# A change to a kernel

A Trainium2 kernel in raw Bass. Each change is traced through the code before it is run; then its result is given, and at the end why.

## The inputs

The reference program's inputs, by name, type and shape:

~~~text
L0_attn_x: float32 [4, 512, 512]
L0_attn_Wq: float32 [512, 2048]
L0_attn_Wk: float32 [512, 2048]
L0_attn_Wv: float32 [512, 2048]
L0_attn_Wa: float32 [512, 2048]
L0_attn_ba: float32 [2048]
L0_attn_Wb: float32 [512, 16]
L0_attn_bb: float32 [16]
L0_attn_Wg: float32 [512, 2048]
L0_attn_Wo: float32 [2048, 512]
L0_attn_cqw: float32 [2048, 1, 4]
L0_attn_cqb: float32 [2048]
L0_attn_ckw: float32 [2048, 1, 4]
L0_attn_ckb: float32 [2048]
L0_attn_cvw: float32 [2048, 1, 4]
L0_attn_cvb: float32 [2048]
L0_attn_ln_w: float32 [128]
L0_attn_ln_b: float32 [128]
L0_ffn_W_up: float32 [2048, 512]
L0_ffn_W_gate: float32 [2048, 512]
L0_ffn_W_down: float32 [512, 2048]
~~~

## The kernel

This version passes the check below. Parts that the changes do not touch are left out, as marked.

~~~python
import numpy as np
import concourse.bass as bass
from concourse import mybir
from contextlib import ExitStack
F32 = mybir.dt.float32
F32R = mybir.dt.float32r
ALU = mybir.AluOpType
ACT = mybir.ActivationFunctionType
AX = mybir.AxisListType
P = 128
B, S, HID = 4, 512, 512
NH, DV, KW = 16, 128, 4
E = 2048
HB = NH * B
CH = 32
NCH = S // CH
BL = 8
NBL = CH // BL
PAIRS = BL * (BL - 1) // 2
KT = HID // P
TOK = B * S
CT = B * CH
# ... lines 23 to 30 left out
    def sb(self, name, shape, dt=F32):
        return self.ctx.enter_context(self.nc.sbuf_tensor(f"{self.phase}_{name}", shape, dt))
    def ps(self, name):
        return self.ctx.enter_context(self.nc.psum_tensor(f"{self.phase}_{name}", [P, 512], F32))
    def sem(self, name):
        return self.ctx.enter_context(self.nc.semaphore(f"{self.phase}_{name}"))
# ... lines 37 to 41 left out
def projections(nc, x, w_mats, ba, wb, bb, conv_w, conv_b, scr):
    with ExitStack() as ctx:
# ... lines 44 to 55 left out
        outs = {n: m.sb(f"o_{n}", [P, NCH, B, CH]) for n in ("q", "k", "ng", "vt", "A", "g")}
        r_out = m.sb("r_out", [P, 2, NCH, B, NBL])
# ... lines 58 to 65 left out
        s_x = [m.sem(f"x{i}") for i in range(4)]
# ... lines 67 to 74 left out
        s_w = [m.sem(f"w{i}") for i in range(5)]
# ... lines 76 to 86 left out
        s_ng = m.sem("ng")
# ... lines 88 to 90 left out
        s_st = {n: m.sem(f"st_{n}") for n in ("q", "k", "ng", "vt", "A", "g", "r")}
# ... lines 92 to 94 left out
        st_dram = {n: scr[n].rearrange("n c h t -> c h n t") for n in outs}
        A, G = 3, 4
# ... lines 97 to 103 left out
        def _(sp):
            for i in range(NT):
                if i >= 4:
                    sp.wait_ge(s_xt, i - 3)
                sp.dma_start(x_in[:, i % 4, :, :], x_rows[i, :, :].rearrange("p (k d) -> p k d", k=KT)).then_inc(s_x[i % 4], 16)
# ... lines 109 to 118 left out
            for mat in range(5):
                sp.dma_start(w_in[:, mat, :, :], w_dram[mat][:, 0, :, :]).then_inc(s_w[mat], 16)
            sp.wait_ge(s_beta, B)
            for b in range(B):
                sp.dma_start(scr["beta"].rearrange("h (c b t) -> h b c t", b=B, t=CH)[:, b, :, :],
                             beta[:, b, :].rearrange("h (c t) -> h c t", t=CH)).then_inc(s_bst, 16)
            sp.wait_ge(s_bst, 16 * B)
            def weights(h):
                sp.wait_ge(s_wlo, 5 * h + 1)
                for mat in range(5):
                    sp.dma_start(w_in[:, mat, :, :], w_dram[mat][:, h, :, :]).then_inc(s_w[mat], 16)
            def head(h, first, left):
                if not first:
                    sp.wait_ge(s_st["ng"], 16 * h)
                sp.dma_start(outs["ng"][:, :, :, :].rearrange("p c b t -> p (c b t)"),
                             scr["beta"][h, :].partition_broadcast(P)).then_inc(s_bb, 16)
# ... lines 135 to 143 left out
                store("ng")
# ... lines 145 to 150 left out
                for i in range(2):
                    sp.dma_start(scr["r"].rearrange("i n c h b k -> i c h n (b k)")[i, :, h, :, :],
# ... lines 153 to 165 left out
        def _(pool):
# ... lines 167 to 171 left out
            at = lambda t, i: t[:, :, :].rearrange("p b (c n i) -> p i b c n", n=NBL, i=BL)[:, i]
# ... lines 173 to 177 left out
            def head(h, first):
                n = [0]
                def step(ins):
# ... lines 181 to 183 left out
                def mul(out, in0, in1, after=None):
                    if after:
                        pool.wait_ge(s_pr, N_PR * h + after)
                    return step(nc.gpsimd.tensor_tensor(out, in0, in1, ALU.mult))
# ... lines 188 to 193 left out
                step(nc.gpsimd.memset(to(tI, mid), 1.0))
                step(nc.gpsimd.tensor_copy(to(tI, mid - 1), at(av, mid - 1)))
# ... lines 196 to 198 left out
                step(nc.gpsimd.tensor_copy(to(tI, 5), at(ra, 4)))
# ... lines 200 to 202 left out
                step(nc.gpsimd.tensor_copy(to(tA, 2), at(ra, 3)))
                k = mul(to(tA, 0), to(tA, 1), at(ra, 1), k)
                step(nc.gpsimd.tensor_copy(to(tA, 4), at(av, 4)))
# ... lines 206 to 211 left out
                k = mul(rv[:, 0, :, 1:, 0:1], to(tA, 7)[:, :, :-1, NBL - 1:], to(tI, 0)[:, :, 1:, 0:1])
                for j in range(1, NBL):
                    before = rv[:, 1, :, :, j - 1:j] if j > 1 else rv[:, 0, :, :, 0:1]
                    k = mul(rv[:, 1, :, :, j:j + 1], before, rv[:, 0, :, :, j:j + 1], k)
                step(nc.gpsimd.tensor_copy(rv[:, 1, :, :, 0:1], rv[:, 0, :, :, 0:1]))
# ... lines 217 to 221 left out
        def _(act):
# ... lines 223 to 233 left out
            for mat in range(5):
                act.wait_ge(s_w[mat], 16)
# ... lines 236 to 238 left out
            def head(h, first, more):
                def split(mat):
                    if more:
                        act.wait_ge(s_w[mat], 16 * h + 32)
# ... lines 243 to 281 left out
        def _(pe):
            pe.wait_ge(s_id, 2)
            for i in range(NT):
                pe.wait_ge(s_x[i % 4], 16 * (i // 4 + 1))
# ... lines 286 to 322 left out
        def _(dve):
# ... lines 324 to 339 left out
            def scaled_v(h):
                dve.wait_ge(s_silu, 3 * h)
                dve.wait_ge(s_pr, N_PR * h)
                for b in range(B):
                    out = outs["vt"][:, :, b, :]
                    last = nc.vector.scalar_tensor_tensor(out=out, in0=tile(cv[2], b), scalar=float(DV) ** 0.5, in1=out,
                                                          op0=ALU.mult, op1=ALU.mult)
                last.then_inc(s_vt, 1)
            def head(h, first, more):
# ... lines 349 to 352 left out
                for mat in range(3):
# ... lines 354 to 363 left out
                    nc.vector.tensor_scalar(out, yy[:, :, KW - 1:], tap(KW - 1), bias, ALU.mult, ALU.add).then_inc(s_tap, 1)
                    for k in range(KW - 1):
                        dve.wait_ge(s_tap, 12 * h + KW * mat + k + 1)
                        nc.vector.scalar_tensor_tensor(out=out, in0=yy[:, :, k:k + S], scalar=tap(k), in1=out,
                                                       op0=ALU.mult, op1=ALU.add).then_inc(s_tap, 1)
# ... lines 369 to 371 left out
                for b in range(B):
                    dve.wait_ge(s_mm, TILES * h + PER_MAT * A + b + 1)
                    nc.vector.tensor_scalar(av[:, b, :], bank[PER_MAT * A + b][:, :], ba_sb[:, bass.ds(h, 1)], Z_MIN,
                                            ALU.add, ALU.max).then_inc(s_z, 1)
                split(A)
                dve.wait_ge(s_exp, h + 1)
                nc.vector.tensor_scalar(ra[:, :, :], ra[:, :, :], 1.0, None, ALU.add).then_inc(s_ra, 1)
                dve.wait_ge(s_ra, h + 1)
                dve.wait_ge(s_bb, 16 * h + 16)
                for b in range(B):
                    out = outs["ng"][:, :, b, :]
                    last = nc.vector.scalar_tensor_tensor(out=out, in0=tile(ra, b), scalar=-1.0 / DV, in1=out,
                                                          op0=ALU.mult, op1=ALU.mult)
                last.then_inc(s_ng, 1)
                split(G)
            head(0, True, True)
            with dve.Fori(1, NH - 1) as h:
                head(h, False, True)
            head(NH - 1, False, False)
            scaled_v(NH)
def recurrence(nc, scr):
    GR = HB // 4
    off = [sum(BL - 1 - i for i in range(j)) for j in range(BL)]
    HALF, QUART = HB // 2, HB // 4
    with ExitStack() as ctx:
        m = Mem(nc, ctx, "pb")
        kq = [m.sb(f"kq{i}", [P, 2, HB, CH]) for i in range(2)]
        ng = m.sb("ng", [P, HB, CH])
        rr = [m.sb(f"rr{i}", [P, 2, HB, NBL]) for i in range(2)]
        vt = m.sb("vt", [P, HB, CH])
        W = m.sb("W", [P, HB, CH])
        O = [m.sb(f"O{i}", [P, HB, CH]) for i in range(2)]
        X = m.sb("X", [P, HB, CH])
        XT = m.sb("XT", [P, GR, P])
        KTr = m.sb("KT", [P, GR, P])
        Gm = m.sb("Gm", [P, GR, 2, 4, CH])
        mask = m.sb("mask", [P, 2, 4, CH])
# ... lines 409 to 415 stand in the diff
        ps = [m.ps(f"ps{i}") for i in range(8)]
        psT, psD, wx = ps[0:2], ps[2:6], ps[6:8]
        w_of = [t[:, 0:HALF * BL].rearrange("p (h t) -> p h t", t=BL) for t in wx]
        x_of = [t[:, HALF * BL:2 * HALF * BL].rearrange("p (h t) -> p h t", t=BL) for t in wx]
        s_id = m.sem("id")
        s_mask = m.sem("mask")
        s_kq = [m.sem(f"kq{i}") for i in range(2)]
        s_ngl = m.sem("ngl")
        s_rl = [m.sem(f"rl{i}") for i in range(2)]
        s_vl = m.sem("vl")
        s_crl = m.sem("crl")
        s_cr = m.sem("cr")
        s_cw = m.sem("cw")
# ... lines 429 to 435 stand in the diff
        s_de = m.sem("de")
        s_gm = m.sem("gm")
        s_w = m.sem("w")
        s_x = m.sem("x")
        s_mul = m.sem("mul")
        s_add = m.sem("add")
        s_wv = m.sem("wv")
        s_tk = m.sem("tk")
        s_wn = m.sem("wn")
        s_rs = m.sem("rs")
        s_us = m.sem("us")
        s_os = [m.sem(f"os{i}") for i in range(2)]
        T_START, T_CH = 12, 32
        T_GRAM = [4, 9, 12, 13]
        T_KT = [22, 23, 26, 27]
        T_XT, T_XT_LAST = [0, 5, 10, 14, 18, 24, 28, 30], [0, 4, 8, 10, 12, 14, 16, 18]
# ... lines 452 to 462 stand in the diff
        flat = lambda t: t.rearrange("p h t -> p (h t)")
        window = lambda w: (slice(16 * w, 16 * w + 16), slice(max(16 * w - BL, 0), 16 * w + BL))
        solved = lambda c, n: 4 * BL * (NBL * c + n + 2)
        @block.sync
        def _(sp):
            def load(dst, name, c, sem):
                sp.dma_start(flat(dst), flat(scr[name][c, :, :, :])).then_inc(sem, 16)
            def load_kq(c, p):
                load(kq[p][:, 0, :, :], "k", c, s_kq[p])
                load(kq[p][:, 1, :, :], "q", c, s_kq[p])
                for i in range(2):
                    sp.dma_start(flat(rr[p][:, i, :, :]), scr["r"][i, c, :, :, :, :].rearrange("p h b n -> p (h b n)")).then_inc(s_rl[p], 16)
            def load_crow(c, hf):
                sp.dma_start(flat(crow[:, :, :]), scr["crow"][c, HALF * hf:HALF * (hf + 1), :].rearrange("h v -> (h v)").partition_broadcast(P)).then_inc(s_crl, 16)
            def write_gram(c, at, j):
                sp.wait_ge(s_te, at + 1 + 4)
                sp.dma_start(scr["gram"][c, 0:CH * HB * CH].rearrange("(j x) -> j x", j=CH)[:, 512 * j:512 * j + 512],
                             gst[:, j % 2, :]).then_inc(s_gw[j % 2], 16)
            def compact(c):
                for k in range(2):
                    sp.wait_ge(s_gw[k], 32 * (c + 1))
                row = HB * CH
                with nc.allow_non_contiguous_dma(reason="compaction to the pairs, once per chunk"):
                    for j in range(BL - 1):
                        first = j * row + j + 1
                        src = scr["gram"][c, first:first + NBL * (BL * row + BL)].rearrange("(n s) -> n s", n=NBL)[:, 0:row]
# ... lines 489 to 527 stand in the diff
                write_gram(0, j, j)
            load(vt[:, :, :], "vt", 0, s_vl)
# ... lines 530 to 536 stand in the diff
            load_kq(1, 1)
            sp.wait_ge(s_cw, 16)
            load_crow(0, 0)
            with sp.Fori(0, NCH // 2 - 1) as i:
                for p in range(2):
                    chunk(i * 2 + p, p, True, True)
            chunk(NCH - 2, 0, True, False)
            chunk(NCH - 1, 1, False, False)
            for p in range(2):
                sp.wait_ge(s_os[p], 8 * NCH + 16 * p)
        def over_chunks(eng, chunk):
            with eng.Fori(0, NCH // 2 - 1) as i:
                for p in range(2):
                    chunk(i * 2 + p, i, p, True)
            chunk(NCH - 2, NCH // 2 - 1, 0, True)
            chunk(NCH - 1, NCH // 2 - 1, 1, False)
        @block.gpsimd
        def _(pool):
            tt = nc.gpsimd.tensor_tensor
            make_identity(nc, pool, ident, s_id)
            nc.gpsimd.memset(warm[:, :], 1.0).then_inc(s_id, 1)
            nc.gpsimd.memset(UT[:, :, :], 0.0).then_inc(s_te, 4)
            nc.gpsimd.memset(O[1][:, :, :], 0.0).then_inc(s_os[1], 16)
            nc.gpsimd.memset(X[:, :, :], 0.0).then_inc(s_x, 4 * BL)
            nc.gpsimd.memset(tmp[:, :, :], 0.0).then_inc(s_de, 4)
            nc.gpsimd.memset(mask[:, :, :, :], 1.0).then_inc(s_mask, 1)
            pool.wait_ge(s_mask, 1)
            nc.gpsimd.affine_select(out=mask[:, :, :, :], in_=mask[:, :, :, :], compare_op=ALU.is_ge, fill=0.0, base=0,
                                    pattern=[[0, 2], [-CH, 4], [0, CH]], channel_multiplier=1).then_inc(s_mask, 1)
            pool.wait_ge(s_mask, 2)
            nc.gpsimd.affine_select(out=mask[:, 0, :, :], in_=mask[:, 0, :, :], compare_op=ALU.is_ge, fill=0.0, base=0,
                                    pattern=[[CH, 4], [1, CH]], channel_multiplier=-1).then_inc(s_mask, 1)
            rows = mask[:, 1, :, :].rearrange("p i (n t) -> p i n t", t=BL)
            nc.gpsimd.affine_select(out=rows, in_=rows, compare_op=ALU.is_ge, fill=0.0, base=BL - 1,
                                    pattern=[[CH, 4], [BL, NBL], [0, BL]], channel_multiplier=-1).then_inc(s_mask, 1)
            def masked(made, w, hf):
                pool.wait_ge(s_te, made + 4)
                for a, steps in enumerate(window(w)):
                    gm = Gm[:, 8 * hf:8 * hf + 8, a, :, steps]
                    by = mask[:, a, :, steps].unsqueeze(1).broadcast_to([P, 8, 4, steps.stop - steps.start])
                    tt(gm, gm, by, ALU.mult).then_inc(s_gm, 1)
            def decay(e):
                uu = UT[:, 8 * e:8 * e + 8, :]
                tt(uu, uu, crow[:, 8 * (e % 4):8 * (e % 4) + 8, :], ALU.mult).then_inc(s_us, 1)
            def less_v(c, at, hf):
                pool.wait_ge(s_vl, 16 * c + 16)
                pool.wait_ge(s_de, at + 4)
# ... lines 584 to 594 stand in the diff
                    for hf in range(2):
                        if n + 1 < NBL:
                            pool.wait_ge(s_tp, T_START + T_CH * c + t_xt(n, hf, more) + 2)
                            xx = X[:, HALF * hf:HALF * (hf + 1), 0:BL * (n + 1)]
                            by = rr[p][:, 0, HALF * hf:HALF * (hf + 1), n + 1:n + 2].broadcast_to([P, HALF, BL * (n + 1)])
                            tt(xx, xx, by, ALU.mult).then_inc(s_rs, 1)
                        if (n, hf) == (0, 0):
                            less_v(c, D_START + D_CH * c, 1)
                        if n == 0:
                            masked(T_START + T_CH * c + t_later(hf, more) + 2, 1, hf)
                        if 2 * n + hf in (3, 4) and more:
                            masked(T_START + T_CH * c + t_first(2 * n + hf - 3) + 2, 0, 2 * n + hf - 3)
                        if n + 1 < NBL and more:
                            if (n, hf) == (1, 0):
                                pool.wait_ge(s_crl, 32 * c + 32)
                                pool.wait_ge(s_dp, D_START + D_CH * c)
                            decay(2 + 2 * n + hf)
            pool.wait_ge(s_mask, 4)
            for hf in range(2):
                masked(8 + 2 * hf + 2, 0, hf)
            over_chunks(pool, chunk)
        @block.scalar
        def _(act):
            def copy_t(at, j, out):
                act.wait_ge(s_tp, at + j + 1)
                nc.scalar.activation(out, psT[j % 2][:, :].rearrange("p (g k) -> p g k", g=4), ACT.Copy).then_inc(s_te, 1)
            def copy_x(c, n, hf):
                act.wait_ge(s_x, 4 * BL * (NBL * c + n + 1) + 2 * BL * (hf + 1))
                nc.scalar.activation(X[:, HALF * hf:HALF * (hf + 1), BL * n:BL * (n + 1)], x_of[hf], ACT.Copy).then_inc(s_xc, 1)
            def copy_gram(at, t, j, c, fresh=False):
                if j >= 2 or not fresh:
                    act.wait_ge(s_gw[j % 2], 16 * (2 * c + j // 2))
                act.wait_ge(s_tp, at + t + 1)
                nc.scalar.activation(gst[:, j % 2, :], psT[t % 2][0:CH, :], ACT.Copy).then_inc(s_te, 1)
            def copy_key(at, first, w, hf):
                for j in range(2):
                    act.wait_ge(s_tp, at + first + j + 1)
                    src = psT[(first + j) % 2][:, :].rearrange("p (g a i t) -> p g a i t", g=4, a=2, i=4)
                    g = 8 * hf + 4 * j
                    for a, steps in enumerate(window(w)):
                        part = slice(16 - (steps.stop - steps.start), 16)
                        last = nc.scalar.activation(Gm[:, g:g + 4, a, :, steps], src[:, :, 1 - a, :, part], ACT.Copy)
                    last.then_inc(s_te, 1)
            def chunk(c, i, p, more):
                at = T_START + T_CH * c
                def copy_kt(j):
                    copy_t(at, T_KT[j], KTr[:, 4 * j:4 * j + 4, :])
                for n in range(NBL):
# ... lines 643 to 667 left out
            for j in range(4):
                act.wait_ge(s_tp, 4 + j + 1)
                nc.scalar.activation(decay_rows[:, 4 * j:4 * j + 4, :], psT[j % 2][0:HB, :].rearrange("p (c v) -> p c v", c=4), ACT.Copy).then_inc(s_te, 1)
# ... lines 671 to 674 left out
        def _(pe):
            pe.wait_ge(s_id, 3)
            def bank_t(at, j):
                pe.wait_ge(s_te, at + j + 3)
                return psT[j % 2]
            def bank_d(at, j):
                pe.wait_ge(s_de, at + j + 1)
                return psD[j % 4]
            def busy(bank, count):
                for _ in range(count):
                    nc.tensor.matmul(bank[:, :], warm[:, 0:P], warm[:, :], start=True, stop=True)
            def transposes(at, j, srcs):
                bank = bank_t(at, j)
                for q, src in enumerate(srcs):
                    last = nc.tensor.transpose(bank[:, q * P:(q + 1) * P], src, ident[:, :])
                last.then_inc(s_tp, 1)
            def gram(at, t, p, j):
                bank = bank_t(at, t)
                for q in range(16):
                    k = kq[p][:, 0, 16 * j + q, :]
                    last = nc.tensor.matmul(bank[0:CH, CH * q:CH * (q + 1)], k, k, start=True, stop=True)
                last.then_inc(s_tp, 1)
            def key_products(at, first, p, w, hf):
                for j in range(2):
                    bank = bank_t(at, first + j)
                    for q in range(4):
                        g = 8 * hf + 4 * j + q
# ... lines 702 to 713 stand in the diff
                    if FILL[2 * n + hf]:
                        busy(bank_t(at_t, t_xt(n, hf, more)), FILL[2 * n + hf])
                    pe.wait_ge(s_xc, 2 * (NBL * c + n) + hf + 1)
                    if n:
                        pe.wait_ge(s_rs, 6 * c + 2 * (n - 1) + hf + 1)
                    for j in range(2):
                        g = 8 * hf + 4 * j
                        transposes(at_t, t_xt(n, hf, more) + j, [flat(X[:, 4 * g + 4 * q:4 * g + 4 * q + 4, :]) for q in range(4)])
                def cross(n, hf):
                    kinds = 2 if n + 1 < NBL else 1
                    if n + 1 < NBL:
                        busy(bank_d(at_d, d_cross(n, hf, more)), 3)
                    pe.wait_ge(s_te, at_t + t_xt(n, hf, more) + 2 + 4)
                    pe.wait_ge(s_gm, 8 * c + 4 * min(n, 1) + 2 * hf + 2)
                    bank = bank_d(at_d, d_cross(n, hf, more))
                    for q in range(8):
                        g = 8 * hf + q
                        last = nc.tensor.matmul(bank[:, 64 * q:64 * q + 32 * kinds].rearrange("p (a i t) -> p a i t", i=4, t=BL),
                                                XT[:, g, :], Gm[:, g, 0:kinds, :, BL * n:BL * (n + 1)], start=True, stop=True)
                    last.then_inc(s_dp, 1)
                def state(r):
                    pe.wait_ge(s_te, at_t + t_xt(NBL - 1, r // 2, more) + r % 2 + 1 + 4)
                    for together in ((0, 1), (2, 3)):
                        pe.wait_ge(s_de, at_d + D_STATE[r] + together[-1] + 1)
                        banks = {i: psD[(D_STATE[r] + i) % 4] for i in together}
                        for q in range(4):
                            for i in together:
                                rows = slice(CH * i, CH * (i + 1))
                                last = nc.tensor.matmul(banks[i][:, q * P:(q + 1) * P], KTr[rows, 4 * r + q, :], XT[rows, 4 * r + q, :],
                                                        start=True, stop=True)
                                if q == 3:
                                    last.then_inc(s_dp, 1)
                def key_transposes(j):
                    transposes(at_t, T_KT[j], [flat(kq[p][:, 0, 4 * g:4 * g + 4, :]) for g in range(4 * j, 4 * j + 4)])
                for n in range(NBL if not more else NBL - 1):
                    for hf in range(2):
                        x_transposes(n, hf)
                        cross(n, hf)
                        if n == 0:
                            key_products(at_t, t_later(hf, more), p, 1, hf)
                        if not more:
                            continue
                        if n == 0:
                            if hf == 0:
                                pe.wait_ge(s_kq[1 - p], 32 * (i + p) + 32)
                            gram(at_t, T_GRAM[hf], 1 - p, hf)
                        if (n, hf) == (1, 0):
                            gram(at_t, T_GRAM[2], 1 - p, 2)
                            gram(at_t, T_GRAM[3], 1 - p, 3)
                        if (n, hf) == (1, 1):
                            key_products(at_t, t_first(0), 1 - p, 0, 0)
                        if (n, hf) == (2, 0):
                            key_products(at_t, t_first(1), 1 - p, 0, 1)
                            key_transposes(0)
                            key_transposes(1)
                        if (n, hf) == (2, 1):
                            key_transposes(2)
                            key_transposes(3)
                if more:
                    x_transposes(NBL - 1, 0)
                    busy(bank_d(at_d, D_STATE[0]), 4)
# ... lines 775 to 795 stand in the diff
                for q in range(4):
                    decays = all_decays[:, 4 * j + q, :].rearrange("p (h n) -> p h n", n=NBL)[:, :, NBL - 1]
                    last = nc.tensor.transpose(bank[0:HB, q * P:(q + 1) * P], decays, ident[:, :])
                last.then_inc(s_tp, 1)
# ... lines 800 to 806 stand in the diff
            tt = nc.vector.tensor_tensor
            blocks = lambda t: t.rearrange("p h (n t) -> p h n t", t=BL)
            groups = lambda t: t.rearrange("p (g i) t -> p g i t", i=4)
# ... lines 810 to 854 stand in the diff
                    if n + 1 < NBL:
                        rb = groups(rr[p][:, 0, hs, n + 1:n + 2]).broadcast_to([P, 8, 4, BL])
                        tt(groups(w_of[hf]), src[:, :, 1, :, :], rb, ALU.mult).then_inc(s_tk, 1)
                    oo = groups(O[p][:, hs, BL * n:BL * (n + 1)])
                    tt(oo, oo, src[:, :, 0, :, :], ALU.add).then_inc(s_de, 1)
                    if n + 1 < NBL:
                        dve.wait_ge(s_tk, 6 * c + 2 * n + hf + 1)
                        dve.wait_ge(s_wv, 2 * c + hf + 1)
                        tt(w_of[hf], w_of[hf], W[:, hs, BL * (n + 1):BL * (n + 2)], ALU.add).then_inc(s_wn, 1)
                def state(r):
                    dve.wait_ge(s_us, 8 * c + 2 * (r + 1))
# ... lines 866 to 894 stand in the diff
        m = Mem(nc, ctx, "pc")
        wo_more = [m.sb(f"wo_in{i}", [P, 4, HID]) for i in range(2)]
        wo_hi = m.sb("wo_hi", [P, NH, HID], F32R)
        wo_lo = m.sb("wo_lo", [P, NH, HID], F32R)
        o_in = [m.sb(f"o_in{i}", [P, NH, CT]) for i in range(2)]
        g_first = m.sb("g_first", [P, NH, CT])
        a_first = m.sb("a_first", [P, NH, CT])
        x_in = [m.sb(f"x_in{i}", [P, HID]) for i in range(2)]
        nrm = m.sb("nrm", [P, NH, DV])
        og = [m.sb(f"og{i}", [P, NH, CT]) for i in range(2)]
        og_hi = [m.sb(f"og_hi{i}", [P, NH, CT], F32R) for i in range(2)]
        og_lo = m.sb("og_lo", [P, NH, CT], F32R)
        lnw = m.sb("lnw", [P, 1])
        lnb = m.sb("lnb", [P, 1])
        eps = m.sb("eps", [P, 1])
        ident = m.sb("ident", [P, P])
        sums = m.sb("sums", [P, NH])
        mu = m.sb("mu", [P, NH])
        nmu = m.sb("nmu", [P, NH])
        ssq = m.sb("ssq", [P, NH])
        dev = m.sb("dev", [P, NH])
        rstd = m.sb("rstd", [P, NH])
# ... lines 917 to 931 left out
        s_x = [m.sem(f"x{i}") for i in range(2)]
# ... lines 933 to 958 left out
        def _(sp):
            flat = lambda t: t.rearrange("p h t -> p (h t)")
            def load(dst, name, c, sem):
                sp.dma_start(flat(dst[:, :, :]), flat(scr[name][c, :, :, :])).then_inc(sem, 16)
            def load_x(c, p):
                for b in range(B):
                    sp.dma_start(x_in[p][b * CH:(b + 1) * CH, :], x.rearrange("b (c t) d -> c b t d", t=CH)[c, b, :, :]).then_inc(s_x[p], 16)
# ... lines 966 to 1011 left out
        def _(pool):
# ... lines 1013 to 1017 left out
            def scaled(c, i, p):
                pool.wait_ge(s_o[p], 16 * i + 16)
                pool.wait_ge(s_a[p], 16 * i + 16)
                nc.gpsimd.tensor_tensor(o_in[p][:, :, :], o_in[p][:, :, :], a_in[p], ALU.mult).then_inc(s_oa, 1)
# ... lines 1022 to 1124 left out
        def _(dve):
            dve.wait_ge(s_c, 33)
            def means(c):
                for j in range(4):
                    dve.wait_ge(s_t, 4 * c + j + 1)
                    nc.vector.tensor_reduce(sums[:, 4 * j:4 * j + 4], ps[j][:, :].rearrange("p (h v) -> p h v", h=4), AX.X, ALU.add).then_inc(s_sum, 1)
                dve.wait_ge(s_sum, 4 * c + 4)
                nc.vector.tensor_scalar(nmu[:, :], sums[:, :], -1.0 / DV, None, ALU.mult).then_inc(s_mu, 1)
                nc.vector.tensor_scalar(mu[:, :], sums[:, :], 1.0 / DV, None, ALU.mult).then_inc(s_mu, 1)
            def normal(c, first=False):
# ... lines 1135 to 1137 left out
                nc.vector.tensor_tensor(shift[:, :], nmu[:, :], rstd[:, :], ALU.mult).then_inc(s_shift, 1)
                for j in range(2, 4):
                    for h in range(4 * j, 4 * j + 4):
                        last = nc.vector.tensor_scalar(nrm[:, h, :], ps[j][:, (h % 4) * P:(h % 4 + 1) * P], mu[:, h:h + 1], rstd[:, h:h + 1],
                                                       ALU.subtract, ALU.mult)
                    last.then_inc(s_nv, 1)
            def gate(c, i, p):
                dve.wait_ge(s_g[p], 16 * i + 16)
                for j in range(4):
                    dve.wait_ge(s_ev, 4 * c + j + 1)
                    nc.vector.tensor_tensor(four(og[p], j), four(og[p], j), g_in[p][:, 4 * j:4 * j + 4, :].rearrange("p h t -> p (h t)"), ALU.mult).then_inc(s_gm, 1)
# ... lines 1149 to 1152 left out
            def residual(c, i, p):
                dve.wait_ge(s_p, c + 1 + 2)
                dve.wait_ge(s_x[p], 64 * i + 64)
                dve.wait_ge(s_st, c + 1)
                nc.vector.tensor_tensor(rs[:, :], ps[6 + p][:, :], x_in[p][:, :], ALU.add).then_inc(s_r, 1)
                dve.wait_ge(s_r, c + 1 + 2)
                nc.vector.bn_stats(bn[:, :], rs[:, :]).then_inc(s_bn, 1)
                nc.vector.tensor_tensor(res[:, bass.ds(c, 1), :], ps[6 + p][:, :].unsqueeze(1), x_in[p][:, :].unsqueeze(1), ALU.add).then_inc(s_res, 1)
# ... lines 1161 to 1195 left out
def ternary(nc, mats, tern, scales):
    NP = E * HID // P // HID
    COUNT = float(E * HID)
    with ExitStack() as ctx:
# ... lines 1200 to 1211 left out
        s_w = [[m.sem(f"w{i}_{j}") for j in range(4)] for i in range(2)]
# ... lines 1213 to 1224 left out
        def _(sp):
            for i in range(3):
                for j in range(4):
# ... lines 1228 to 1230 left out
                    sp.dma_start(w[i % 2][:, 4 * j:4 * j + 4, :], part_in).then_inc(s_w[i % 2][j], 16)
# ... lines 1232 to 1236 left out
        def _(act):
            def absolute(i, j):
                act.wait_ge(s_w[i % 2][j], 16 * (i // 2 + 1))
# ... lines 1240 to 1268 left out
        def _(dve):
            for i in range(3):
                dve.wait_ge(s_abs, 4 * i + 4)
                nc.vector.tensor_reduce(tot[:, i:i + 1], part[:, i, :], AX.X, ALU.add).then_inc(s_tot, 1)
                dve.wait_ge(s_sum, i + 1)
                nc.vector.tensor_scalar(scales[:, i:i + 1], ps[i % 2][:, 0:1], 1.0 / COUNT, 1e-8, ALU.mult, ALU.add).then_inc(s_sc, 1)
                dve.wait_ge(s_sc, 3 * i + 1)
                nc.vector.tensor_scalar(half[:, i, 0:1], scales[:, i:i + 1], 0.5, None, ALU.mult).then_inc(s_sc, 1)
                nc.vector.tensor_scalar(half[:, i, 1:2], scales[:, i:i + 1], -0.5, None, ALU.mult).then_inc(s_sc, 1)
# ... lines 1278 to 1291 left out
def feed_forward(nc, tern, scales, res, stat, out):
    EB = E // 512
    with ExitStack() as ctx:
# ... lines 1295 to 1448 left out
        def _(dve):
# ... lines 1450 to 1455 left out
            def x1(c, p):
                nc.vector.tensor_scalar(x1s[p][:, :], tile(res, c), stat[:, bass.ds(c, 1), 0:1].rearrange("p o d -> p (o d)"),
                                        rstd[:, bass.ds(c, 1)], ALU.subtract, ALU.mult).then_inc(s_x1, 1)
# ... lines 1459 to 1461 left out
            def hidden(c, e):
                dve.wait_ge(s_si, EB * c + e + 1)
                nc.vector.scalar_tensor_tensor(out=hid[e % 2][:, :], in0=ps[2 * (e % 2) + 1][:, :], scalar=scales[:, 1:2], in1=sil[e % 2][:, :],
                                               op0=ALU.mult, op1=ALU.mult).then_inc(s_h, 1)
# ... lines 1466 to 1468 left out
            def output(c, i, p):
# ... lines 1470 to 1472 left out
                nc.vector.scalar_tensor_tensor(out=ys[p][:, :], in0=ps[6][:, :], scalar=scales[:, 2:3], in1=x1s[p][:, :],
                                               op0=ALU.mult, op1=ALU.add).then_inc(s_r, 1)
# ... lines 1475 to 1502 left out
            def last_norm(c, p):
# ... lines 1504 to 1506 left out
                nc.vector.tensor_scalar(ys[p][:, :], ys[p][:, :], mv[:, 0:1], rs[:, 0:1], ALU.subtract, ALU.mult).then_inc(s_y, 1)
# ... lines 1508 to 1517 left out
def layer(nc, x, Wq, Wk, Wv, Wa, ba, Wb, bb, Wg, Wo, cqw, cqb, ckw, ckb, cvw, cvb, ln_w, ln_b, W_up, W_gate, W_down, out):
    scr = {n: nc.dram_tensor(f"scratch_{n}", (NCH, P, NH, CT), F32, kind="Internal").ap() for n in ("q", "k", "ng", "vt", "A", "g", "o")}
    scr["beta"] = nc.dram_tensor("scratch_beta", (NH, TOK), F32, kind="Internal").ap()
    scr["r"] = nc.dram_tensor("scratch_r", (2, NCH, P, NH, B, NBL), F32, kind="Internal").ap()
    scr["crow"] = nc.dram_tensor("scratch_crow", (NCH, HB, P), F32, kind="Internal").ap()
    scr["gram"] = nc.dram_tensor("scratch_gram", (NCH, (BL - 1) * HB * CH + NBL * (BL * HB * CH + BL)), F32, kind="Internal").ap()
    scr["pairs"] = nc.dram_tensor("scratch_pairs", (NCH, NBL, HB, PAIRS), F32, kind="Internal").ap()
    projections(nc, x, [Wq, Wk, Wv, Wa, Wg], ba, Wb, bb, [cqw, ckw, cvw], [cqb, ckb, cvb], scr)
    recurrence(nc, scr)
    with ExitStack() as ctx:
# ... lines 1528 to 1530 left out
        attention_out(nc, x, Wo, ln_w, ln_b, scr, res, stat)
# ... lines 1532 to 1553 left out
~~~

## The check

Each version is built for the chip and then run in the instruction-level simulator with its race detector on. The run must end, and the outputs must be finite and agree with the reference within bounds. A version can fail by a data race, a semaphore race, a deadlock, NaN or inf, wrong values, a read of memory that it has not written, or a refusal by the build. The simulator fills memory that was never written with NaN and refuses most reads of bytes that still belong to an earlier tile.

## Change 1, to the kernel above

~~~diff
--- before.py
+++ after.py
@@ -409,7 +409,7 @@
         crow = m.sb("crow", [P, HALF, P])
         UT = m.sb("UT", [P, HB, P])
         gst = m.sb("gst", [CH, 2, 512])
-        gb = [m.sb(f"gb{i}", [P, HB, PAIRS]) for i in range(2)]
+        gb = [m.sb(f"gb{i}", [P, HB, PAIRS]) for i in range(NBL)]
         tmp = m.sb("tmp", [P, HB, BL - 1])
         ident = m.sb("ident", [P, P])
         warm = m.sb("warm", [P, 512], mybir.dt.bfloat16)
@@ -429,7 +429,7 @@
         s_xc = m.sem("xc")
         s_gw = [m.sem(f"gw{i}") for i in range(2)]
         s_gc = m.sem("gc")
-        s_gb = [m.sem(f"gb{i}") for i in range(2)]
+        s_gb = [m.sem(f"gb{i}") for i in range(NBL)]
         s_tp = m.sem("tp")
         s_te = m.sem("te")
         s_dp = m.sem("dp")
@@ -452,11 +452,11 @@
         t_xt = lambda n, hf, more: (T_XT if more else T_XT_LAST)[2 * n + hf]
         t_later = lambda hf, more: 2 + (5 if more else 4) * hf
         t_first = lambda hf: 16 + 4 * hf
-        D_START, D_CH = 8, 32
-        d_cross = lambda n, hf, more: 14 + 9 * hf if n == NBL - 1 and more else 2 * n + hf
-        D_STATE = [6, 10, 15, 19]
-        d_s = lambda j: 24 + j
-        FILL = [0, 0, 0, 2, 2, 0, 6, 8]
+        D_START, D_CH = 10, 32
+        d_cross = lambda n, hf, more: 26 + hf if n == NBL - 1 and more else 2 * n + hf
+        D_STATE = [6, 10, 14, 18]
+        d_s = lambda j: 22 + j if j < 4 else 24 + j
+        FILL = [6, 0, 0, 2, 2, 0, 6, 10]
         all_decays = Gm[:, :, :, :, :].rearrange("p g a i t -> p (g a i t)").rearrange("p (c x) -> p c x", c=NCH)
         decay_rows = crow[0:HB, 0:NCH, :]
         block = ctx.enter_context(nc.Block())
@@ -489,39 +489,39 @@
                         sp.dma_start(scr["pairs"][c, :, :, off[j]:off[j + 1]],
                                      src.rearrange("n (h t) -> n h t", t=CH)[:, :, 0:BL - 1 - j]).then_inc(s_gc, 16)
             def load_gb(c, n):
-                sp.dma_start(flat(gb[n % 2][:, :, :]), scr["pairs"][c, n, :, :].rearrange("h k -> (h k)").partition_broadcast(P)).then_inc(s_gb[n % 2], 16)
+                sp.dma_start(flat(gb[n][:, :, :]), scr["pairs"][c, n, :, :].rearrange("h k -> (h k)").partition_broadcast(P)).then_inc(s_gb[n], 16)
             def chunk(c, p, more, more2):
                 at = T_START + T_CH * c
                 if more:
                     write_gram(c + 1, at + T_GRAM[0], 0)
-                sp.wait_ge(s_x, solved(c, 0))
-                load_gb(c, 2)
-                if more:
                     write_gram(c + 1, at + T_GRAM[1], 1)
                     sp.wait_ge(s_us, 8 * c + 4)
                     load_crow(c, 1)
                     write_gram(c + 1, at + T_GRAM[2], 2)
                     write_gram(c + 1, at + T_GRAM[3], 3)
                     compact(c + 1)
-                sp.wait_ge(s_x, solved(c, 1))
-                load_gb(c, 3)
-                if more:
-                    sp.wait_ge(s_gc, 16 * (BL - 1) * (c + 2))
                     sp.wait_ge(s_wv, 2 * c + 2)
                     load(vt[:, :, :], "vt", c + 1, s_vl)
+                    sp.wait_ge(s_gc, 16 * (BL - 1) * (c + 2))
+                    for n in range(2):
+                        sp.wait_ge(s_x, solved(c, n))
+                        load_gb(c + 1, n)
                 if more2:
                     sp.wait_ge(s_us, 8 * (c + 1))
                     load_crow(c + 1, 0)
                 if more:
                     sp.wait_ge(s_x, solved(c, 2))
-                    load_gb(c + 1, 0)
+                    load_gb(c + 1, 2)
+                if more2:
+                    sp.wait_ge(s_tp, at + T_KT[3] + 1)
+                    sp.wait_ge(s_wn, 6 * c + 6)
+                    load_kq(c + 2, p)
+                if more:
                     sp.wait_ge(s_x, solved(c, 3))
                     load(ng[:, :, :], "ng", c + 1, s_ngl)
-                    load_gb(c + 1, 1)
+                    load_gb(c + 1, 3)
                 sp.wait_ge(s_de, D_START + D_CH * c + d_cross(NBL - 1, 1, more) + 1 + 4)
                 sp.dma_start(flat(scr["o"][c, :, :, :]), flat(O[p][:, :, :])).then_inc(s_os[p], 16)
-                if more2:
-                    load_kq(c + 2, p)
             load_kq(0, 0)
             sp.dma_start(all_decays, scr["r"][1, :, :, :, :, :].rearrange("c p h b n -> p c (h b n)")).then_inc(s_cr, 16)
             for j in range(4):
@@ -530,7 +530,7 @@
             compact(0)
             load(ng[:, :, :], "ng", 0, s_ngl)
             sp.wait_ge(s_gc, 16 * (BL - 1))
-            for n in range(2):
+            for n in range(NBL):
                 load_gb(0, n)
             sp.wait_ge(s_te, 8 + 4)
             sp.dma_start(scr["crow"].rearrange("c h v -> h c v"), decay_rows).then_inc(s_cw, 16)
@@ -584,11 +584,11 @@
                 ww = W[:, HALF * hf:HALF * (hf + 1), BL:]
                 tt(ww, ww, vt[:, HALF * hf:HALF * (hf + 1), BL:], ALU.subtract).then_inc(s_wv, 1)
             def chunk(c, i, p, more):
-                less_v(c, D_START + D_CH * c - 4, 0)
+                less_v(c, D_START + D_CH * c - 6, 0)
                 pool.wait_ge(s_rl[p], 32 * i + 32)
                 if more:
                     pool.wait_ge(s_crl, 32 * c + 16)
-                    pool.wait_ge(s_dp, D_START + D_CH * c - 4)
+                    pool.wait_ge(s_dp, D_START + D_CH * c - 6)
                     decay(0)
                     decay(1)
                 for n in range(NBL):
@@ -702,12 +702,12 @@
                         last = nc.tensor.matmul(bank[:, q * P:(q + 1) * P].rearrange("p (a i t) -> p a i t", a=2, i=4),
                                                 flat(kq[p][:, 0, 4 * g:4 * g + 4, :]), kq[p][:, :, 4 * g:4 * g + 4, 16 * w:16 * w + 16], start=True, stop=True)
                     last.then_inc(s_tp, 1)
-            def state_products(at, d, p, j):
+            def state_products(at, d, p, j, by=1):
                 bank = bank_d(at, d)
                 for q in range(8):
                     last = nc.tensor.matmul(bank[:, 64 * q:64 * q + 64].rearrange("p (a t) -> p a t", a=2), UT[:, 8 * j + q, :],
                                             kq[p][:, :, 8 * j + q, :], start=True, stop=True)
-                last.then_inc(s_dp, 1)
+                last.then_inc(s_dp, by)
             def chunk(c, i, p, more):
                 at_t, at_d = T_START + T_CH * c, D_START + D_CH * c
                 def x_transposes(n, hf):
@@ -775,21 +775,24 @@
                     state(0)
                     x_transposes(NBL - 1, 1)
                     state(1)
+                    busy(bank_t(at_t, T_CH), 2)
+                    state(2)
+                    busy(bank_t(at_t, T_CH), 2)
+                    state(3)
+                    busy(bank_t(at_t, T_CH), 2)
+                    pe.wait_ge(s_de, at_d + D_STATE[1] + 4 + 4)
+                    for j in range(4):
+                        state_products(at_d, d_s(j), 1 - p, j)
                     cross(NBL - 1, 0)
-                    state(2)
-                    busy(bank_t(at_t, T_CH), 3)
-                    state(3)
                     cross(NBL - 1, 1)
-                    for r in range(4):
-                        pe.wait_ge(s_de, at_d + D_STATE[r] + 4 + 4)
-                        state_products(at_d, d_s(2 * r), 1 - p, 2 * r)
-                        state_products(at_d, d_s(2 * r + 1), 1 - p, 2 * r + 1)
+                    for j in range(4, 8):
+                        state_products(at_d, d_s(j), 1 - p, j)
             pe.wait_ge(s_kq[0], 32)
             for j in range(4):
                 gram(0, j, 0, j)
             pe.wait_ge(s_te, 4)
             for j in range(4):
-                state_products(0, j, 0, j)
+                state_products(D_START - D_CH, d_s(j), 0, j, 3 if j == 3 else 1)
             pe.wait_ge(s_cr, 16)
             for j in range(NCH // 4):
                 bank = bank_t(0, 4 + j)
@@ -800,7 +803,7 @@
             for hf in range(2):
                 key_products(0, 8 + 2 * hf, 0, 0, hf)
             for j in range(4, 8):
-                state_products(0, j, 0, j)
+                state_products(D_START - D_CH, d_s(j), 0, j)
             over_chunks(pe, chunk)
         @block.vector
         def _(dve):
@@ -810,45 +813,45 @@
             def tile(at, j):
                 dve.wait_ge(s_dp, at + j + 1)
                 return psD[j % 4]
-            def start(at, d, c, p, hf):
+            def start(at, d, c, p, hf, by=1):
                 for j in range(4):
                     src = tile(at, d + j)[:, :].rearrange("p (h a t) -> p h a t", h=8, a=2)
                     hs = slice(HALF * hf + 8 * j, HALF * hf + 8 * j + 8)
                     cr = rr[p][:, 1, hs, :].unsqueeze(3).broadcast_to([P, 8, NBL, BL])
                     tt(w_of[hf][:, 8 * j:8 * j + 8, :], src[:, :, 0, 0:BL], rr[p][:, 1, hs, 0:1].broadcast_to([P, 8, BL]), ALU.mult)
                     tt(blocks(W[:, hs, :])[:, :, 1:, :], blocks(src[:, :, 0, :])[:, :, 1:, :], cr[:, :, 1:, :], ALU.mult)
-                    tt(blocks(O[p][:, hs, :]), blocks(src[:, :, 1, :]), cr, ALU.mult).then_inc(s_de, 1)
+                    tt(blocks(O[p][:, hs, :]), blocks(src[:, :, 1, :]), cr, ALU.mult).then_inc(s_de, by if j == 3 else 1)
                 dve.wait_ge(s_vl, 16 * c + 16)
                 dve.wait_ge(s_de, at + d + 4 + 4)
                 tt(w_of[hf], w_of[hf], vt[:, HALF * hf:HALF * (hf + 1), 0:BL], ALU.subtract).then_inc(s_w, 1)
+            def solve(c, n, hf):
+                m28 = 28 * (NBL * c + n) + 14 * hf
+                x0 = 4 * BL * (NBL * c + n + 1) + 2 * BL * hf
+                if n == 0:
+                    dve.wait_ge(s_w, 2 * c + hf + 1)
+                else:
+                    dve.wait_ge(s_wn, 6 * c + 2 * (n - 1) + hf + 1)
+                dve.wait_ge(s_gb[n], 16 * (2 * c + n // 2 + 1))
+                quarters = [(q, slice(QUART * q, QUART * (q + 1)), slice(QUART * (2 * hf + q), QUART * (2 * hf + q + 1))) for q in range(2)]
+                ws, xs = w_of[hf], x_of[hf]
+                for t in range(BL):
+                    step = BL * n + t
+                    w = BL - 1 - t
+                    for q, qs, hs in quarters:
+                        if t:
+                            dve.wait_ge(s_add, m28 + 2 * (t - 1) + q + 1)
+                        tt(xs[:, qs, t], ng[:, hs, step], ws[:, qs, t], ALU.mult).then_inc(s_x, 1)
+                    if not w:
+                        break
+                    for q, qs, hs in quarters:
+                        dve.wait_ge(s_x, x0 + 2 * t + q + 1)
+                        tt(tmp[:, hs, 0:w], gb[n][:, hs, off[t]:off[t] + w], xs[:, qs, t:t + 1].broadcast_to([P, QUART, w]),
+                           ALU.mult).then_inc(s_mul, 1)
+                    for q, qs, hs in quarters:
+                        dve.wait_ge(s_mul, m28 + 2 * t + q + 1)
+                        tt(ws[:, qs, t + 1:BL], ws[:, qs, t + 1:BL], tmp[:, hs, 0:w], ALU.add).then_inc(s_add, 1)
             def chunk(c, i, p, more):
                 at = D_START + D_CH * c
-                def solve(n, hf):
-                    m28 = 28 * (NBL * c + n) + 14 * hf
-                    x0 = 4 * BL * (NBL * c + n + 1) + 2 * BL * hf
-                    if n == 0:
-                        dve.wait_ge(s_w, 2 * c + hf + 1)
-                    else:
-                        dve.wait_ge(s_wn, 6 * c + 2 * (n - 1) + hf + 1)
-                    dve.wait_ge(s_gb[n % 2], 16 * (2 * c + n // 2 + 1))
-                    quarters = [(q, slice(QUART * q, QUART * (q + 1)), slice(QUART * (2 * hf + q), QUART * (2 * hf + q + 1))) for q in range(2)]
-                    ws, xs = w_of[hf], x_of[hf]
-                    for t in range(BL):
-                        step = BL * n + t
-                        w = BL - 1 - t
-                        for q, qs, hs in quarters:
-                            if t:
-                                dve.wait_ge(s_add, m28 + 2 * (t - 1) + q + 1)
-                            tt(xs[:, qs, t], ng[:, hs, step], ws[:, qs, t], ALU.mult).then_inc(s_x, 1)
-                        if not w:
-                            break
-                        for q, qs, hs in quarters:
-                            dve.wait_ge(s_x, x0 + 2 * t + q + 1)
-                            tt(tmp[:, hs, 0:w], gb[n % 2][:, hs, off[t]:off[t] + w], xs[:, qs, t:t + 1].broadcast_to([P, QUART, w]),
-                               ALU.mult).then_inc(s_mul, 1)
-                        for q, qs, hs in quarters:
-                            dve.wait_ge(s_mul, m28 + 2 * t + q + 1)
-                            tt(ws[:, qs, t + 1:BL], ws[:, qs, t + 1:BL], tmp[:, hs, 0:w], ALU.add).then_inc(s_add, 1)
                 def cross(n, hf):
                     src = tile(at, d_cross(n, hf, more))[:, :].rearrange("p (g a i t) -> p g a i t", g=8, a=2, i=4)
                     hs = slice(HALF * hf, HALF * (hf + 1))
@@ -866,29 +869,30 @@
                     for i in range(4):
                         uu = UT[:, 16 * r:16 * r + 16, :].rearrange("p (q i) v -> p q i v", i=4)[:, :, i, :]
                         tt(uu, uu, tile(at, D_STATE[r] + i)[:, :].rearrange("p (q v) -> p q v", q=4), ALU.add).then_inc(s_de, 1)
-                dve.wait_ge(s_ngl, 16 * c + 16)
+                start(at, -4, c, p, 1)
                 for n in range(NBL):
                     for hf in range(2):
-                        if (n, hf) == (0, 1):
-                            start(at, -4, c, p, 1)
                         if n:
                             cross(n - 1, hf)
-                        solve(n, hf)
+                        if n or hf:
+                            solve(c, n, hf)
                 if not more:
                     cross(NBL - 1, 0)
                     cross(NBL - 1, 1)
                     return
-                state(0)
-                state(1)
-                cross(NBL - 1, 0)
-                state(2)
-                state(3)
-                cross(NBL - 1, 1)
+                for r in range(4):
+                    state(r)
                 dve.wait_ge(s_rl[1 - p], 32 * (i + p) + 32)
                 dve.wait_ge(s_os[1 - p], 16 * (i + 1))
                 start(at, d_s(0), c + 1, 1 - p, 0)
+                dve.wait_ge(s_ngl, 16 * c + 32)
+                solve(c + 1, 0, 0)
+                cross(NBL - 1, 0)
+                cross(NBL - 1, 1)
             dve.wait_ge(s_rl[0], 32)
-            start(0, 0, 0, 0, 0)
+            start(D_START - D_CH, d_s(0), 0, 0, 0, 3)
+            dve.wait_ge(s_ngl, 16)
+            solve(0, 0, 0)
             over_chunks(dve, chunk)
 def attention_out(nc, x, wo, ln_w, ln_b, scr, res, stat):
     with ExitStack() as ctx:
~~~

### Trace

1. Hunks in order.
- 409 and 429: `gb` and `s_gb` grow from 2 to `NBL` = 4 entries each.
- 452: D numbering changes. `D_START` becomes 10, the last crosses become tiles 26 and 27, `D_STATE` is [6,10,14,18], `d_s` is 22..25 and 28..31, and `FILL` changes.
- 489: SP's `load_gb` uses `gb[n]` and `s_gb[n]`; loads of gb, vt and kq are reordered.
- 530: the prologue loads four gb blocks.
- 584: Pool offsets go from -4 to -6.
- 702, 775, 800: `state_products` gets `by`; the chunk tail on PE is reordered.
- 810, 866: `start` gets `by`, `solve` moves out of `chunk` and reads `gb[n]`, and solve(c+1,0,0) runs in the tail of chunk c.

2. Space. One `gb` is 64·28·4 = 7168 bytes per partition. The sum: kq 32768, ng 8192, rr 4096, vt 8192, W 8192, O 16384, X 8192, XT 8192, KT 8192, Gm 16384, mask 1024, crow 16384, UT 32768, gst 4096, gb 28672, tmp 1792, ident 512, warm 1024. The total is 205056. The Trainium skill's SBUF page gives about 208 KiB usable, which is 212992. It fits with about 7,800 bytes to spare. Two more semaphores leave this phase's list below the 256 on the core, of which some are reserved.

3. Prologue D tiles. PE issues `state_products(D_START - D_CH, d_s(j), 0, j, 3 if j == 3 else 1)`. The base is -22, so the tiles are 0..3 and `s_dp` goes 1, 2, 3, 6. The banks are `psD[22%4]` = 2, then 3, 0, 1. DVE's `tile(-22, 22+j)` waits for 1..4 and takes the same banks. Its increments move `s_de` from 4 to 5, 6, 7, 10. Does the jump by 3 free a bank early? Tiles for j = 4..7 are numbered 6..9 on banks 0..3. Tile 6 reuses the bank of tile 2 and waits for `s_de` ≥ 7, reached when tile 2 is read. Tile 7 waits for 8, which only the j == 3 increment passes. That closes it.

4. Chunk 0 start. `start(at, -4, c, p, 1)` reads relative tiles -4..-1, absolute 6..9, and waits for `s_dp` 7..10. The banks are `psD[-4%4]` = 0..3, as PE wrote. Relative tile 0 is absolute 10 on bank 0; it waits for `s_de` ≥ 11, which needs tile 6 read. The absolute-to-bank map (T+2)%4 holds throughout.

5. Pool offsets. `less_v(c, D_START + D_CH * c - 6, 0)` at c = 0 waits for `s_de` ≥ 8, which only the final increment to 10 meets, so half 0 of W is written. For c = 1 it waits for 40, which is tiles through 35; the hf-0 start tiles are 32..35. `decay(0)` waits for `s_dp` ≥ 4, met at 6, after tile 3. These close.

6. Can the vt load overwrite columns 0:BL before DVE subtracts them? SP dropped `solved(c, 1)` before `load(vt...)`, leaving `s_wv` ≥ 2c+2. That alone does not cover DVE's `tt(w_of[hf], w_of[hf], vt[...,0:BL], ALU.subtract).then_inc(s_w, 1)`. However, `write_gram(c + 1, at + T_GRAM[3], 3)` comes earlier on SP and waits for that tile's `s_te`. PE emits the gram at (1,0) after x_transposes(1,0), which waits for `s_xc`. ACT's copy_x(0,1,0) waits for `s_x` ≥ 64+16 = 80. That needs all 32 increments of block 0, both halves, and half 1 waits for `s_w` ≥ 2. Closed.

7. gb slots, first trips. The prologue's `for n in range(NBL): load_gb(0, n)` gives each of `s_gb[0..3]` one +16, so every one stands at 16. In chunk 0, SP issues load_gb(1,0) and load_gb(1,1) after `solved(0,0)` = 64 and `solved(0,1)` = 96. Overwriting `gb[0]` at `s_x` ≥ 64 is safe: the last x of a half follows the `s_add` wait behind the last multiply that reads gb.

8. Does the DVE wait match one increment per chunk? The line is `dve.wait_ge(s_gb[n], 16 * (2 * c + n // 2 + 1))`. With two semaphores each got two loads per chunk, so the count was 2c + n//2 + 1. With four, `s_gb[n]` has had only c + 1 loads when block n of chunk c is ready. At c = 0:
- n = 0: wait 16, present 16.
- n = 1: wait 16, present 16.
- n = 2: wait 16·(0+1+1) = 32, present 16.
- n = 3: wait 32, present 16.

9. Who could raise `s_gb[2]` from 16 to 32? Only `load_gb(c + 1, 2)` in SP's chunk 0, and the line above it is `sp.wait_ge(s_x, solved(c, 2))`. solved(0,2) = 4·8·(0+2+2) = 128. `s_x` starts at 32 from Pool's `memset(X...)` and gains 32 per block: 64 after block 0, 96 after block 1, 128 only after all of block 2. DVE's solve(0,2,0) waits on `s_gb[2]` before its first `tt(...).then_inc(s_x, 1)`, so `s_x` stays at 96. DVE waits for SP and SP waits for DVE. ACT's copy_x(0,2,0) needs 112 and stops, then PE's x_transposes(2,0) stops on `s_xc`. DMA timing does not change this, since a load adds exactly 16.

10. Is the stall reached? Blocks 0 and 1 need `s_gb[0]`, `s_gb[1]` ≥ 16, `s_ngl` ≥ 16 and `s_w`, `s_wn`, all supplied before it. SP's compact(1), crow and vt waits rest on blocks 0 and 1 only. Moving `start(…, 1)` ahead of the loop touches `wx[1]`, while ACT's copy of half 0 reads `wx[0]`, so no bank is shared there. `busy` for `FILL[0]` takes its bank through `bank_t`'s wait. No earlier fault appears.

11. Remaining places, briefly. The chunk tail, solve(c+1,0,0) before cross(3,·), and the later kq load come after block 2 of chunk 0 and are never reached. The same formula would also ask solve(1,0,0) for 48 where `s_gb[0]` holds 32.

12. Weighing. The tile renumbering, `by`, Pool offsets and space close. The gb wait kept its two-slot count while the semaphores became four, and this blocks on every schedule at block 2 of chunk 0. The forecast is a hang there, between DVE on `s_gb[2]` ≥ 32 and SP on `s_x` ≥ 128.

Verdict before the run: it deadlocks (chance of passing: 2 in 100).

### Result

The version deadlocked.

~~~text
DeadlockException: Deadlock detected!
simulate(): machine quiescent with 9 timeline(s) still parked — deadlock:
  Core 0: PE waits for ACT, ACT waits for DVE, DVE waits for SP, SP waits for PL, PL waits for PE.
  The program has branches, so an instruction said to be still to come may never run.
  Core 0: PE is stuck at I-3589 (RegisterAlu, just before kernel.py:689): pb_xc (Sem152) is 4 and must be >= 5. ACT I-2537 (Activation, kernel.py:623) adds 1 on each pass of its loop, and ACT is stuck in that loop at I-2655; 31 more instructions would add to it.
  Core 0: ACT is stuck at I-2655 (Activation, kernel.py:623): pb_x (Sem166) is 96 and must be >= 112. DVE I-5568 (TensorTensor, kernel.py:843) adds 1 on each pass of its loop, and DVE is stuck in that loop at I-6048; 495 more instructions would add to it.
  Core 0: DVE is stuck at I-6048 (TensorTensor, kernel.py:843): pb_gb2 (Sem158) is 16 and must be >= 32. SP I-1953 (DMACopy, kernel.py:492) would add 16, but comes 4 instructions after I-12861, where SP is stuck; 2 more instructions would add to it.
  Core 0: SP is stuck at I-12861 (FusedRegOps, just before kernel.py:476): pb_us (Sem173) is 6 and must be >= 8. PL I-2285 (TensorTensor, kernel.py:580) adds 1 on each pass of its loop, and PL is stuck in that loop at I-2332; 23 more inst
~~~

## Trying a fix

Steps 8 and 9 found this fault: line 843 is solve's multiply, held at `pb_gb2` 16 against 32, and SP's line 492 supplies the increment too late. A repair must count one load per chunk for every slot, 16·(c+1), including `solve(c + 1, 0, 0)`.

~~~diff
--- before.py
+++ after.py
@@ -832,5 +832,5 @@
                 else:
                     dve.wait_ge(s_wn, 6 * c + 2 * (n - 1) + hf + 1)
-                dve.wait_ge(s_gb[n], 16 * (2 * c + n // 2 + 1))
+                dve.wait_ge(s_gb[n], 16 * (c + 1))
                 quarters = [(q, slice(QUART * q, QUART * (q + 1)), slice(QUART * (2 * hf + q), QUART * (2 * hf + q + 1))) for q in range(2)]
                 ws, xs = w_of[hf], x_of[hf]
~~~

The prologue gives each slot 16 and chunk c adds one load for c+1, so every wait is met, the last one included. The tail now runs for the first time. Its tiles 22 to 31 are produced and read in one order, the state waits cover UT and x_of[0], and the wait for `s_us` 8(c+1) orders Pool's last rr read before the early reload. The left-out ACT lines remain the main risk. Chance of passing: 87 in 100.

The patched version passed the check.

The run confirms that one load per slot per chunk is the right count, the early `solve(c + 1, 0, 0)` included; the patched version was not run on a chip. The patch cures the fault. It gives up no overlap and no part of the change, and no printed line needs the same mending. The reordered tail, the `by` argument and the earlier `load_kq` passed together; no run tested one alone, so none is proven.

## Why change 1 failed

A wait for at least a count never passes when it asks for more than the increments that can arrive without it passing. Before the change two slots each took two loads per chunk, so `2 * c + n // 2 + 1` was exact, and block 2's load waited only for block 0. The rule is the code's own arithmetic. The Trainium skill's hang page lists unsatisfiable semaphore waits as a cause of hangs, so a chip would hang too (not run).

The trace in hindsight. The forecast was right. Step 8 decided it, and step 9 reached the values 96 and 112 that the message prints.

Step 9, "DVE waits for SP and SP waits for DVE", is false as a direct pair: SP waits for Pool, on `s_us` ≥ 8 with 6 present, and the ring runs on through PE and ACT to DVE. Step 10, "crow and vt waits rest on blocks 0 and 1 only", is false for the wait before `load_crow(c + 1, 0)`: 8 needs the two decays of n = 2. Step 12, "SP on `s_x` ≥ 128", is false: SP stops earlier, at `s_us` ≥ 8.

The pass of the patched version shows that the build and the simulator accept the space, the renumbering, `by` and the moved loads. That pass does not settle them on the chip.

To carry over. When a buffer ring and its semaphores grow from two slots to one per block, recount every wait formula by loads per semaphore. Then walk the loading queue wait by wait to find the first one that blocks.
